# A change to a kernel

A Trainium2 kernel in raw Bass. Each change is traced through the code before it is run; then its result is given, and at the end why.

## The inputs

From the reference program:

~~~python
kernel_name = 'mk_macaron_d1_jaxref_r8_4f45bb'
~~~

The reference program's inputs, by name, type and shape:

~~~text
L0_attn_x: float32 [8, 1024, 128]
L0_attn_time_decay: float32 [128]
L0_attn_time_first: float32 [128]
L0_attn_time_mix_k: float32 [1, 1, 128]
L0_attn_time_mix_v: float32 [1, 1, 128]
L0_attn_time_mix_r: float32 [1, 1, 128]
L0_attn_Wk: float32 [128, 128]
L0_attn_Wv: float32 [128, 128]
L0_attn_Wr: float32 [128, 128]
L0_attn_Wo: float32 [128, 128]
L0_ffn_Wq: float32 [128, 512]
L0_ffn_Wkv: float32 [128, 1024]
L0_ffn_Ws: float32 [128, 8]
L0_ffn_Wo: float32 [8, 64, 128]
L0_ffn_bo: float32 [8, 128]
~~~

## The kernel

This version passes the check below. Parts that the changes do not touch are left out, as marked.

~~~python
from contextlib import ExitStack
import concourse.bass as bass
from concourse import mybir
F32 = mybir.dt.float32
F32R = mybir.dt.float32r
BF16 = mybir.dt.bfloat16
I32 = mybir.dt.int32
U32 = mybir.dt.uint32
ALU = mybir.AluOpType
ACT = mybir.ActivationFunctionType
AX = mybir.AxisListType
P = 128
NB, T, C = 8, 1024, 128
NT = T // P
H, DH, TOPK = 8, 64, 3
NS = (TOPK * T + H * (P - 1)) // P
SLOTS = NS * P
EPS = 1e-5
# ... lines 19 to 26 stand in the diff
    def done(self, ins):
        self.n += 1
        ins.then_inc(self.sem, 1)
    def wait(self):
        self.eng.wait_ge(self.sem, self.start + self.n)
        if self.passed is not None:
            self.eng.sem_inc(self.passed, 1)
    def link(self, ins):
        self.done(ins)
        self.wait()
class Tile:
    def __init__(self, t, least, half):
        self.t, self.least, self.par, self.same = t, least, least % 2, half
    def live(self):
        return 0 <= self.least < NS
class Step:
    def __init__(self, s, i=None):
        self.s, self.i = s, i
    def tile(self, c):
        t = self.s + c
        if self.i is None:
            return Tile(t, t, t // 2)
# ... lines 49 to 55 stand in the diff
                    step(Step(s + par, i))
            s = stop
# ... lines 58 to 61 left out
def build(nc, x_in, time_decay, time_first, mix_k, mix_v, mix_r, rk_w, rv_w, rr_w, ro_w,
          q_w, kv_w, s_w, o_w, o_b, out):
    ctx = ExitStack()
    with ctx:
        def sb(name, shape, dt=F32):
            return ctx.enter_context(nc.sbuf_tensor(name, shape, dt))
        def sem(name):
            return ctx.enter_context(nc.semaphore(name))
        x_slots = nc.dram_tensor("x_slots", (2 * SLOTS, C), F32, kind="Internal").ap()
        y_slots = nc.dram_tensor("y_slots", (2 * SLOTS, C), F32, kind="Internal").ap()
        x = sb("x", [P, NB * T])
        A_hi = sb("A_hi", [P, H * T], F32R)
        A_lo = sb("A_lo", [P, H * T], F32R)
# ... lines 75 to 89 stand in the diff
        ones = sb("ones", [P, P], BF16)
        lower = sb("lower", [P, H, H])
# ... lines 92 to 97 left out
        rden = sb("rden", [P, 2])
        stats = sb("stats", [P, NT, 6])
        mv = sb("mv", [P, NT, 2])
        rstd = sb("rstd", [P, 2, NT])
        powr = sb("powr", [P, NT])
# ... lines 103 to 108 stand in the diff
        slot_now = sb("slot_now", [P, TOPK, NT], U32)
        gate_next = sb("gate_next", [P, TOPK, NT])
# ... lines 111 to 117 stand in the diff
            n = 1
            for d in shape:
                n *= d
            names = "abc"[:len(shape)]
            v = work[:, at:at + n]
            at += n
            if len(shape) > 1:
# ... lines 125 to 145 stand in the diff
        assert at <= work.shape[1]
        def area(i, n=T):
            return work[:, i * (T + 2):i * (T + 2) + n]
        S = ctx.enter_context(nc.psum_tensor("S", [P, 2, T], F32))
# ... lines 150 to 158 stand in the diff
        cols_made, bias_made = sem("cols_made"), sem("bias_made")
        stats_made, mv_made, rstd_made, xn_made = sem("stats_made"), sem("mv_made"), sem("rstd_made"), sem("xn_made")
        xn_turned, xT_made = sem("xn_turned"), sem("xT_made")
        logits_made, eg_made, eg1_made, sg_made = sem("logits_made"), sem("eg_made"), sem("eg1_made"), sem("sg_made")
        mask_made, rank_made, rank_copied = sem("mask_made"), sem("rank_made"), sem("rank_copied")
        slots_made, scattered = sem("slots_made"), sem("scattered")
        a_made, a_hi_made, a_lo_made = sem("a_made"), sem("a_hi_made"), sem("a_lo_made")
        v_made, v_hi_made, v_lo_made = sem("v_made"), sem("v_hi_made"), sem("v_lo_made")
        xs_loaded = [sem(f"xs_loaded{i}") for i in range(2)]
# ... lines 168 to 189 stand in the diff
            run(NB - 1, NB - 1 + layer * NB, False)
        @block.sync
        def _(sp):
            for b in range(NB):
                sp.dma_start(x[:, b * T:(b + 1) * T].rearrange("p (n c) -> p n c", c=C),
                             x_in[b].rearrange("(n p) c -> p n c", p=P)).then_inc(loaded, 16)
            sp.dma_start(wq_raw, q_w).then_inc(loaded, 16)
            sp.dma_start(wk_raw, kv_w[:, 0:512]).then_inc(loaded, 16)
            sp.dma_start(wv[:, :], kv_w[:, 512:1024]).then_inc(loaded, 16)
            sp.dma_start(ws[:, :], s_w).then_inc(loaded, 16)
# ... lines 200 to 206 stand in the diff
                sp.dma_start(cols[:, i:i + 1], v.rearrange("(c o) -> c o", o=1)).then_inc(loaded, 16)
            for i, v in enumerate((mix_k, mix_v, mix_r)):
                sp.dma_start(cols[:, 2 + i:3 + i], v.rearrange("a b c -> c (a b)")).then_inc(loaded, 16)
# ... lines 210 to 216 stand in the diff
                def step(st):
                    a = st.tile(AHEAD + 1)
                    if a.live():
                        if a.least >= 2:
                            sp.wait_ge(xs_turned, f * NS + a.t - 1)
                        sp.dma_start(xs[:, a.par, :], x_slots[bass.ds(first + a.t * P, P), :]).then_inc(xs_loaded[a.par], 16)
# ... lines 223 to 231 left out
            for b in range(NB):
                sp.dma_start(out[b].rearrange("(n p) c -> p n c", p=P),
                             x[:, b * T:(b + 1) * T].rearrange("p (n c) -> p n c", c=C)).then_inc(stored, 16)
            sp.wait_ge(stored, 16 * NB)
        @block.gpsimd
        def _(pool):
            pool.memset(zeros, 0.0).then_inc(pool_setup, 1)
            pool.memset(ones_f, 1.0).then_inc(consts, 1)
            pool.memset(ones[:, :], 1.0).then_inc(consts, 1)
            pool.memset(powr[:, :], -0.5).then_inc(consts, 1)
# ... lines 242 to 248 stand in the diff
                               pattern=[[1, P]], channel_multiplier=-1).then_inc(consts, 1)
            pool.affine_select(out=lower[:, :, :], in_=ones_h, compare_op=ALU.is_gt, fill=0.0, base=0,
# ... lines 251 to 257 stand in the diff
                pool.wait_ge(mv_made, r + 1)
                pool.sem_inc(passed, 1)
                pool.tensor_scalar(rstd[:, 0, :], mv[:, :, 1], EPS, None, ALU.add).then_inc(pow_chain, 1)
                pool.wait_ge(pow_chain, r + 1)
                pool.tensor_tensor(rstd[:, 1, :], rstd[:, 0, :], powr[:, :], ALU.pow).then_inc(rstd_made, 1)
            def gates(b, f):
                ch = Chain(pool, gate_chain, f * GATE_CHAIN, passed)
                low = lower[:, :, :].unsqueeze(1).broadcast_to([P, NT, H, H])
                def total(src, tmp, dst):
                    ch.link(pool.tensor_tensor(tmp[..., 0:4], src[..., 0:4], src[..., 4:8], ALU.add))
                    ch.link(pool.tensor_tensor(tmp[..., 0:2], tmp[..., 0:2], tmp[..., 2:4], ALU.add))
                    ch.link(pool.tensor_tensor(dst, tmp[..., 0:1], tmp[..., 1:2], ALU.add))
                def by_head(i):
# ... lines 271 to 278 stand in the diff
                h_of = sg.unsqueeze(3).broadcast_to([P, NT, H, H])
                ch.link(pool.tensor_tensor(c1, g_of, h_of, ALU.subtract))
                ch.link(pool.tensor_scalar(c2, c1, 0.0, None, ALU.is_equal))
                ch.link(pool.tensor_tensor(c2, c2, low, ALU.mult))
                ch.link(pool.tensor_scalar(c1, c1, 0.0, None, ALU.is_gt))
# ... lines 284 to 295 stand in the diff
                m1, m2 = c1[:, 0], c2[:, 0]
                tiles, first_tile = nh[:, 0], nh[:, 1]
                ch.link(pool.tensor_tensor(m1, count, steps[:, :, :], ALU.subtract))
# ... lines 299 to 323 left out
            def prepare(b, f, r):
# ... lines 325 to 328 left out
                for j in range(TOPK):
                    for n in range(NT):
                        pool.indirect_dma_start(
                            out=x_slots, out_offset=bass.IndirectOffsetOnAxis(ap=slot_next[:, j, n:n + 1], axis=0),
                            in_=xn[:, n * C:(n + 1) * C], in_offset=None).then_inc(scattered, 16)
            def turn_over(f):
                ch = Chain(pool, add_chain, f * COMBINE)
                ch.done(pool.tensor_copy(slot_now[:, :, :], slot_next[:, :, :]))
                ch.link(pool.tensor_copy(gate_now[:, :, :], gate_next[:, :, :]))
            def combine(b, f):
# ... lines 339 to 359 stand in the diff
                f0 = layer * NB
                prepare(0, f0, 2 * layer * NB)
                turn_over(f0)
# ... lines 363 to 375 left out
        def _(act):
            act.wait_ge(w_turned, 1)
            act.activation(wqT.rearrange("p h c -> p (h c)"), S[0:DH, 0, :], ACT.Copy).then_inc(w_copied, 1)
            act.activation(wkT.rearrange("p h c -> p (h c)"), S[0:DH, 1, :], ACT.Copy).then_inc(w_copied, 1)
            act.activation(rw_T[:, :, :].rearrange("p a b -> p (a b)"), TP[:, 0:512], ACT.Copy).then_inc(w_copied, 1)
            act.wait_ge(g_made, 1)
# ... lines 382 to 389 stand in the diff
            def gate_exp(f):
                act.wait_ge(logits_made, f + 1)
                act.activation(eg, logit_ps, ACT.Exp, scale=-1.0).then_inc(eg_made, 1)
# ... lines 393 to 414 stand in the diff
                            if p.least >= 2:
                                act.wait_ge(o_made, f * NS + p.t - 1)
                            act.activation(pT_hi[:, p.par, i * 512:(i + 1) * 512], TP[:, i * 512:(i + 1) * 512],
# ... lines 418 to 440 stand in the diff
                            act.wait_ge(p_turned, (f * NS + e.t) * 2 - 2)
                        act.activation(probs[:, e.par, :], S[:, e.par, :], ACT.Exp, bias=mx[:, e.par:e.par + 1],
# ... lines 443 to 477 stand in the diff
                ins.then_inc(stats_made, 1)
                dve.wait_ge(stats_made, r + 1)
                dve.sem_inc(passed, 1)
                for n in range(NT):
                    ins = dve.bn_aggr(mv[:, n, :], stats[:, n, :])
                ins.then_inc(mv_made, 1)
            def norm_apply(b, r):
                dve.wait_ge(rstd_made, r + 1)
                for n in range(NT):
                    ins = dve.tensor_scalar(xn[:, n * C:(n + 1) * C], x[:, bass.ds(b * T + n * C, C)],
                                            mv[:, n, 0:1], rstd[:, 1, n:n + 1], ALU.subtract, ALU.mult)
                ins.then_inc(xn_made, 1)
            def gate_scores(f):
                dve.wait_ge(eg_made, f + 1)
# ... lines 492 to 521 stand in the diff
                            part = slice(i * 512, (i + 1) * 512)
                            dve.wait_ge(pT_hi_made, (f * NS + p.t) * 2 + (i + 1))
                            dve.tensor_tensor(pT_lo[:, p.par, part], TP[:, part], pT_hi[:, p.par, part].bitcast(F32),
                                              ALU.subtract).then_inc(pT_lo_made, 1)
                    a = st.tile(AHEAD)
                    if a.live():
                        dve.wait_ge(xs_hi_made, f * NS + a.t + 1)
                        dve.tensor_tensor(xs_lo[:, a.par, :], xT_ps, xs_hi[:, a.par, :].bitcast(F32),
                                          ALU.subtract).then_inc(xs_lo_made, 1)
                    m = st.tile(SCORED)
                    if m.live():
                        dve.wait_ge(s_made, f * NS + m.t + 1)
# ... lines 534 to 539 stand in the diff
                        norm_apply(b + 1, f + (layer * NB + 1))
                pipeline(dve, step, between)
            def ffn(layer):
# ... lines 543 to 548 stand in the diff
                norm_stats(b, r)
                norm_apply(b, r)
                ch = Chain(dve, wkv_chain, b * WKV_CHAIN)
                now, last = xT[:, 1:1 + T], xT[:, 0:T]
                dve.wait_ge(xT_made, r + 1)
                ch.link(dve.tensor_tensor(area(0), now, last, ALU.subtract))
# ... lines 555 to 566 stand in the diff
                ch.link(dve.tensor_tensor_scan(p_new, w.broadcast_to([P, T]), k, NEG_INF, ALU.add, ALU.max))
                dve.scalar_tensor_tensor(out=area(1), in0=p_old, scalar=w, in1=p_new,
                                         op0=ALU.add, op1=ALU.subtract).then_inc(arg_made, 1)
# ... lines 570 to 576 stand in the diff
                dve.memset(bb[:, 0:1], 0.0)
                ch.done(dve.tensor_tensor_scan(bb[:, 1:1 + T], area(1), area(2), 0.0, ALU.mult, ALU.add))
                ch.link(dve.tensor_tensor(tmp, area(2), v, ALU.mult))
# ... lines 580 to 589 stand in the diff
                dve.tensor_tensor(area(2), area(1), tmp, ALU.mult).then_inc(rw_made, 1)
                dve.wait_ge(ro_made, b + 1)
                xb = x[:, bass.ds(b * T, T)]
                dve.tensor_tensor(xb, TP[:, :], xb, ALU.add).then_inc(wkv_done, 1)
                dve.wait_ge(wkv_done, b + 1)
# ... lines 595 to 601 stand in the diff
            with dve.Fori(0, NB) as b:
                time_mix(b)
            ffn(1)
        @block.tensor
        def _(pe):
            pe.wait_ge(loaded, 16 * NLOAD)
            pe.wait_ge(consts, NCONST)
# ... lines 609 to 611 left out
            for i in range(4):
                ins = pe.transpose(TP[:, i * C:(i + 1) * C], rw_raw[:, i, :], ident[:, :])
            ins.then_inc(w_turned, 1)
            pe.wait_ge(w_copied, 3)
            for h in range(H):
# ... lines 617 to 623 stand in the diff
                    ins = pe.transpose(TP[:, n * P:(n + 1) * P], xn[:, n * C:(n + 1) * C], ident[:, :])
                ins.then_inc(xn_turned, 1)
            def xT_tile(n):
                return xT[:, 1 + n * P:1 + (n + 1) * P]
            def logits(f):
                for n in range(NT):
# ... lines 630 to 635 stand in the diff
                for d in range(1, NT):
                    pe.matmul(rank_ps[:, d * H:NT * H], ones[:, :], m[:, 0:(NT - d) * H], start=False,
                              stop=(d == NT - 1), skip_group_check=True)
# ... lines 639 to 679 stand in the diff
                            else:
                                pe.wait_ge(v_lo_made, (f + 1) * NT)
                            for n in range(4 * i, 4 * i + 4):
# ... lines 683 to 704 stand in the diff
                        if q.least >= 2:
                            pe.wait_ge(p_made, f * NS + q.t - 1)
                        else:
                            pe.wait_ge(a_lo_made, (f + 1) * H)
                        for n, (xx, A) in enumerate(((xs_hi, A_hi), (xs_lo, A_hi), (xs_hi, A_lo))):
                            for i in range(2):
                                ins = pe.matmul(S[:, q.par, i * 512:(i + 1) * 512], xx[:, q.par, :],
# ... lines 712 to 727 stand in the diff
                pipeline(pe, step, lambda s: None)
                pe.wait_ge(y_copied, (f + 1) * NS)
            def ffn(layer):
                f0, r0 = layer * NB, 2 * layer * NB
                turn(r0)
                pe.wait_ge(xT_made, r0 + 1)
                logits(f0)
# ... lines 735 to 740 stand in the diff
                turn(b + NB)
                for i, dst in enumerate((S[:, 0, :], S[:, 1, :], TP[:, :])):
                    pe.wait_ge(mixed, b * 3 + (i + 1))
                    for c in range(2):
                        ins = pe.matmul(dst[:, c * 512:(c + 1) * 512], rw_T[:, i, :], area(1 + i)[:, c * 512:(c + 1) * 512],
                                        start=True, stop=True)
                    ins.then_inc(kvr_made, 1)
                pe.wait_ge(rw_made, b + 1)
                for n in range(NT):
                    ins = pe.matmul(TP[:, n * C:(n + 1) * C], area(2)[:, n * P:(n + 1) * P], rw_T[:, 3, :],
# ... lines 751 to 769 left out
    for i, (shape, dtype) in enumerate(_OUTS):
# ... lines 771 to 776 left out
~~~

## The check

Each version is built for the chip and then run in the instruction-level simulator with its race detector on. The run must end, and the outputs must be finite and agree with the reference within bounds. A version can fail by a data race, a semaphore race, a deadlock, NaN or inf, wrong values, a read of memory that it has not written, or a refusal by the build. The simulator fills memory that was never written with NaN and refuses most reads of bytes that still belong to an earlier tile.

## Change 1, to the kernel above

~~~diff
--- before.py
+++ after.py
@@ -19,8 +19,10 @@
 NEG_INF = -1e38
 SCALE = DH ** -0.5
 GATE_CHAIN, WKV_CHAIN = 62, 13
-AHEAD, SCORED, BEHIND = 3, 2, 3
-LN_STEP, TURN_STEP, LOGIT_STEP, RANK_STEP = 12, 12, 13, 21
+WORK = 6336
+AHEAD, SCORED, BEHIND = 3, 2, 2
+LN_STEP, TURN_STEP, LOGIT_STEP, RANK_STEP, KEY_STEP = 8, 8, 9, 15, NS - SCORED
+VALUE_TILES = {-3: (0, 1, 2), -2: (3, 4, 5), -1: (6, 7)}
 class Chain:
     def __init__(self, eng, sem, start, passed=None):
         self.eng, self.sem, self.start, self.passed, self.n = eng, sem, start, passed, 0
@@ -49,7 +51,7 @@
         return Tile(self.i * 2 + t, t, self.i + t // 2)
 def pipeline(eng, step, between):
     s = -AHEAD
-    for stop, looped in ((6, 0), (12, 1), (14, 0), (20, 1), (22, 0), (26, 1), (NS + BEHIND, 0)):
+    for stop, looped in ((10, 0), (14, 1), (16, 0), (26, 1), (NS + BEHIND, 0)):
         if looped:
             with eng.Fori(0, (stop - s) // 2) as i:
                 for par in range(2):
@@ -75,15 +77,16 @@
         V = sb("V", [P, H, NT, 2, DH], F32R)
         xn = sb("xn", [P, NT * C])
         xT = sb("xT", [P, 1 + T])
-        pT_hi = sb("pT_hi", [P, 2, T], F32R)
-        pT_lo = sb("pT_lo", [P, 2, T], F32R)
+        pT = sb("pT", [P, 2, 2, T], F32R)
+        V_now = sb("V_now", [P, 2, NT * 2 * DH], F32R)
+        pT_hi, pT_lo = pT[:, :, 0, :], pT[:, :, 1, :]
         xs_hi = sb("xs_hi", [P, 2, P], F32R)
         xs_lo = sb("xs_lo", [P, 2, P], F32R)
         GT = sb("GT", [P, H, C])
         wv = sb("wv", [P, H * DH])
         wo = sb("wo", [P, H * C])
-        bias = sb("bias", [33, H * C], F32R)
-        ones33 = sb("ones33", [33, P], F32R)
+        bias = sb("bias", [NT * H, T])
+        gT = sb("gT", [NT * H, P])
         ws = sb("ws", [P, H])
         ident = sb("ident", [P, P])
         tri = sb("tri", [P, P], BF16)
@@ -103,6 +106,9 @@
         mask_b = sb("mask_b", [P, NT, H], BF16)
         ranks_sb = sb("ranks_sb", [P, NT * H + H])
         nh = sb("nh", [P, 4, H])
+        eg = sb("eg", [P, NT * H])[:, :]
+        sg = sb("sg", [P, NT, H])[:, :, :]
+        dense = sb("dense", [P, NT * H])
         flip = sb("flip", [P, 1])
         slot_f = sb("slot_f", [P, TOPK, NT])
         slot_next = sb("slot_next", [P, TOPK, NT], U32)
@@ -111,7 +117,7 @@
         gate_now = sb("gate_now", [P, TOPK, NT])
         head_next = sb("head_next", [1, 32], I32)
         head_of = sb("head_of", [1, 2 * 32], I32)
-        work = sb("work", [P, 8 * (T + 2)])
+        work = sb("work", [P, WORK])
         at = 0
         def take(*shape):
             nonlocal at
@@ -125,21 +131,18 @@
                 v = v.rearrange(f"p ({' '.join(names)}) -> p {' '.join(names)}", **dict(zip(names, shape)))
             return v
         probs = take(2, T)
-        y_got = take(TOPK, NT, C)
+        y_got = take(2, T)
         cmp1 = take(NT, H, H)
         cmp2 = take(NT, H, H)
-        small = take(8, NT * H)
-        o_sb = take(2, 2 * DH)
+        small = take(7, NT * H)
         oT = take(2, P)
         xs = take(2, C)
         y_sb = take(2, C)
-        eg = take(NT * H)
-        sg = take(NT, H)
-        assert at <= work.shape[1]
+        assert at <= work.shape[1], at
         at = 0
         wq_raw, wk_raw = take(512), take(512)
         wqT, wkT = take(H, C)[0:DH], take(H, C)[0:DH]
-        zeros = take(NS * C)
+        zeros = take(C)
         rw_raw = take(4, C)
         ones_f, ones_h, iota_f = take(P), take(H, H), take(32 * H // 4 * 4)
         iota_i = iota_f.bitcast(I32)
@@ -150,9 +153,9 @@
         TP = ctx.enter_context(nc.psum_tensor("TP", [P, T], F32))
         OB = ctx.enter_context(nc.psum_tensor("OB", [P, 512], F32))
         MB = ctx.enter_context(nc.psum_tensor("MB", [P, 512], F32))
-        xT_ps, oT_ps, y_ps = MB[:, 0:128], MB[:, 128:256], MB[:, 256:384]
+        xT_ps, y_ps, gT_ps = MB[:, 0:128], MB[:, 128:256], MB[0:NT * H, 256:384]
         logit_ps, rank_ps, count_ps = MB[:, 384:448], MB[:, 384:448], MB[:, 448:456]
-        o_ps = OB[:, 0:2 * DH]
+        o_ps = OB[:, 0:2 * P]
         loaded, zeroed, consts, pool_setup = sem("loaded"), sem("zeroed"), sem("consts"), sem("pool_setup")
         w_turned, w_copied = sem("w_turned"), sem("w_copied")
         g_made, g_copied = sem("g_made"), sem("g_copied")
@@ -168,22 +171,31 @@
         xs_turned, xs_hi_made, xs_lo_made = sem("xs_turned"), sem("xs_hi_made"), sem("xs_lo_made")
         s_made, max_made, p_made = sem("s_made"), sem("max_made"), sem("p_made")
         p_turned, pT_hi_made, pT_lo_made = sem("p_turned"), sem("pT_hi_made"), sem("pT_lo_made")
-        o_made, rden_made, o_normed = sem("o_made"), sem("rden_made"), sem("o_normed")
-        o_turned, oT_copied, y_made, y_copied = sem("o_turned"), sem("oT_copied"), sem("y_made"), sem("y_copied")
+        v_now_made, o_made, rden_made, oT_made = sem("v_now_made"), sem("o_made"), sem("rden_made"), sem("oT_made")
+        oT_half, y_made, y_copied = sem("oT_half"), sem("y_made"), sem("y_copied")
+        dense_made, gT_turned, gT_made, b_made, b_added = (sem("dense_made"), sem("gT_turned"), sem("gT_made"),
+                                                           sem("b_made"), sem("b_added"))
         y_stored = [sem(f"y_stored{i}") for i in range(2)]
-        y_gathered, ffn_done = sem("y_gathered"), sem("ffn_done")
-        mixed, kvr_made, kvr_copied = sem("mixed"), sem("kvr_made"), sem("kvr_copied")
+        y_gathered, ffn_done = [sem(f"y_gathered{j}") for j in range(TOPK)], sem("ffn_done")
+        mixed, kvr_made, r_exp_made = sem("mixed"), sem("kvr_made"), sem("r_exp_made")
         arg_made, exp_made, rw_made, ro_made, wkv_done = (sem("arg_made"), sem("exp_made"), sem("rw_made"),
                                                           sem("ro_made"), sem("wkv_done"))
         gate_chain, wkv_chain, add_chain, pow_chain = (sem("gate_chain"), sem("wkv_chain"), sem("add_chain"),
                                                        sem("pow_chain"))
         stored = sem("stored")
         passed = sem("passed")
-        NCONST = 14
-        NLOAD = NB + 7 + 4 + 5
+        NCONST = 13
+        NLOAD = NB + 6 + 4 + 5
         NDMA = TOPK * NT * 16
-        COMBINE = 6
+        COMBINE = 8
         block = ctx.enter_context(nc.Block())
+        V_all = V[:, :, :, :, :].rearrange("p h n a d -> p (h n a d)")
+        def head_on(eng, b, t):
+            return nc.values_load(head_of[0:1, bass.ds((b % 2) * 32 + t, 1)], engines=[eng.engine], min_val=0, max_val=H - 1,
+                                  skip_runtime_bounds_check_because="it counts the heads that start no later than the "
+                                  "tile, less one: head 0 always does, and there are H")
+        def key_heads(s):
+            return range(2 * (s - KEY_STEP), 2 * (s - KEY_STEP) + 2)
         def runs(eng, layer, run):
             with eng.Fori(0, NB - 1) as b:
                 run(b, b + layer * NB, True)
@@ -200,7 +212,9 @@
             for i in range(2):
                 sp.dma_start(wo[i * DH:(i + 1) * DH, :].rearrange("d (h e) -> d h e", h=H),
                              o_w.rearrange("h d e -> d h e")).then_inc(loaded, 16)
-            sp.dma_start(xT[0:1, 1:1 + T], o_b.rearrange("(o h) e -> o (h e)", o=1)).then_inc(loaded, 16)
+            sp.wait_ge(bias_made, 1)
+            for n in range(NT):
+                sp.dma_start(bias[n * H:(n + 1) * H, n * C:(n + 1) * C], o_b).then_inc(bias_made, 16)
             for i, w in enumerate((rk_w, rv_w, rr_w, ro_w)):
                 sp.dma_start(rw_raw[:, i, :], w).then_inc(loaded, 16)
             for i, v in enumerate((time_decay, time_first)):
@@ -210,7 +224,7 @@
             sp.wait_ge(pool_setup, 1)
             for half in (x_slots[0:SLOTS], x_slots[SLOTS:2 * SLOTS], y_slots[SLOTS:2 * SLOTS]):
                 sp.dma_start(half.rearrange("(n p) c -> p n c", p=P),
-                             zeros.rearrange("p (n c) -> p n c", c=C)).then_inc(zeroed, 16)
+                             zeros.unsqueeze(1).broadcast_to([P, NS, C])).then_inc(zeroed, 16)
             def run(b, f, _):
                 first = (b % 2) * SLOTS
                 sp.wait_ge(scattered, (f + 1) * NDMA)
@@ -242,7 +256,7 @@
             pool.memset(xT[:, 0:1], 0.0).then_inc(consts, 1)
             pool.memset(ones_h, 1.0).then_inc(consts, 1)
             pool.memset(flip[:, :], float(SLOTS)).then_inc(consts, 1)
-            pool.wait_ge(consts, 7)
+            pool.wait_ge(consts, 6)
             pool.affine_select(out=ident[:, :], in_=ones_f, compare_op=ALU.is_equal, fill=0.0, base=0,
                                pattern=[[-1, P]], channel_multiplier=1).then_inc(consts, 1)
             pool.affine_select(out=tri[:, :], in_=ones[:, :], compare_op=ALU.is_gt, fill=0.0, base=0,
@@ -251,7 +265,7 @@
                                pattern=[[1, H], [-1, H]], channel_multiplier=0).then_inc(consts, 1)
             pool.iota(iota_i[:, 0:H * H], [[0, H], [P, H]], base=0, channel_multiplier=0).then_inc(consts, 1)
             pool.iota(iota_i[:, H * H:H * H + 32], [[1, 32]], base=0, channel_multiplier=0).then_inc(consts, 1)
-            pool.wait_ge(consts, 12)
+            pool.wait_ge(consts, 11)
             pool.tensor_copy(steps[:, :, :].rearrange("p a b -> p (a b)"), iota_i[:, 0:H * H]).then_inc(consts, 1)
             pool.tensor_copy(tile_no[:, :], iota_i[0:1, H * H:H * H + 32]).then_inc(consts, 1)
             def root(r):
@@ -271,8 +285,9 @@
                     return small[:, i, :].rearrange("p (n h) -> p n h", h=H)
                 c1 = cmp1
                 c2 = cmp2
-                before, mask, chosen_before, slot, sel, pick, weight, tmp8 = (by_head(i) for i in range(8))
-                not_chosen, half = sel, before
+                before, mask, chosen_before, slot, sel, pick, weight = (by_head(i) for i in range(7))
+                not_chosen, half, tmp8 = sel, before, cmp1[:, :, 0, :]
+                dense_w = dense[:, :].rearrange("p (n h) -> p n h", h=H)
                 pool.wait_ge(sg_made, f + 1)
                 pool.sem_inc(passed, 1)
                 g_of = sg.unsqueeze(2).broadcast_to([P, NT, H, H])
@@ -284,12 +299,13 @@
                 ch.link(pool.tensor_tensor(c1, c1, c2, ALU.add))
                 total(c1, c2, before.unsqueeze(3))
                 ch.link(pool.tensor_scalar(mask, before, float(TOPK), None, ALU.is_lt))
+                ch.link(pool.tensor_scalar(half, sg, 0.5, None, ALU.mult))
+                pool.tensor_tensor(dense_w, mask, half, ALU.mult).then_inc(dense_made, 1)
                 pool.tensor_copy(mask_b[:, :, :], mask).then_inc(mask_made, 1)
                 ch.link(pool.tensor_tensor(c1, mask.unsqueeze(2).broadcast_to([P, NT, H, H]), low, ALU.mult))
                 total(c1, c2, chosen_before.unsqueeze(3))
                 ch.link(pool.tensor_scalar(not_chosen, mask, -float(H), float(H), ALU.mult, ALU.add))
                 ch.link(pool.tensor_tensor(chosen_before, chosen_before, not_chosen, ALU.add))
-                ch.link(pool.tensor_scalar(half, sg, 0.5, None, ALU.mult))
                 pool.wait_ge(rank_copied, f + 1)
                 pool.sem_inc(passed, 1)
                 count = ranks_sb[:, NT * H:].unsqueeze(2).broadcast_to([P, H, H])
@@ -339,21 +355,25 @@
                 pool.wait_ge(y_stored[0], (f + 1) * (16 * 16))
                 pool.wait_ge(y_stored[1], (f + 1) * (15 * 16))
                 pool.sem_inc(passed, 1)
-                for j in range(TOPK):
+                xb = x[:, bass.ds(b * T, T)]
+                ch = Chain(pool, add_chain, f * COMBINE + 2, passed)
+                def gather(j):
                     for n in range(NT):
                         pool.indirect_dma_start(
-                            out=y_got[:, j, n, :], out_offset=None, in_=y_slots,
-                            in_offset=bass.IndirectOffsetOnAxis(ap=slot_now[:, j, n:n + 1], axis=0)).then_inc(y_gathered, 16)
-                ch = Chain(pool, add_chain, f * COMBINE + 2)
-                pool.wait_ge(y_gathered, (f + 1) * NDMA)
-                g = gate_now[:, :, :].rearrange("p j n -> p (j n)").unsqueeze(2).broadcast_to([P, TOPK * NT, C])
-                yy = work[:, 2 * T:5 * T].rearrange("p (m c) -> p m c", c=C)
-                ch.link(pool.tensor_tensor(yy, yy, g, ALU.mult))
-                y0, y1, y2 = (work[:, (2 + j) * T:(3 + j) * T] for j in range(TOPK))
-                ch.link(pool.tensor_tensor(y0, y0, y1, ALU.add))
-                ch.link(pool.tensor_tensor(y0, y0, y2, ALU.add))
-                xb = x[:, bass.ds(b * T, T)]
-                ch.link(pool.tensor_tensor(xb, xb, y0, ALU.add))
+                            out=y_got[:, j % 2, n * C:(n + 1) * C], out_offset=None, in_=y_slots,
+                            in_offset=bass.IndirectOffsetOnAxis(ap=slot_now[:, j, n:n + 1], axis=0)).then_inc(y_gathered[j], 16)
+                gather(0)
+                gather(1)
+                pool.wait_ge(b_added, f + 1)
+                for j in range(TOPK):
+                    y = y_got[:, j % 2, :].rearrange("p (n c) -> p n c", c=C)
+                    pool.wait_ge(y_gathered[j], (f + 1) * (NT * 16))
+                    g = gate_now[:, j, :].unsqueeze(2).broadcast_to([P, NT, C])
+                    ch.link(pool.tensor_tensor(y, y, g, ALU.mult))
+                    ch.link(pool.tensor_tensor(xb, xb, y_got[:, j % 2, :], ALU.add))
+                    if j + 2 < TOPK:
+                        pool.sem_inc(passed, 1)
+                        gather(j + 2)
                 assert ch.n == COMBINE - 2
                 pool.sem_inc(ffn_done, 1)
             def ffn(layer):
@@ -382,8 +402,6 @@
             act.activation(GT[:, :, :].rearrange("p h c -> p (h c)"), S[:, 0, :], ACT.Copy, scale=SCALE).then_inc(g_copied, 1)
             act.wait_ge(loaded, 16 * NLOAD)
             act.activation(cols[:, 5:6], cols[:, 0:1], ACT.Exp).then_inc(cols_made, 1)
-            act.wait_ge(bias_made, 1)
-            act.activation(bias[0:1, :], xT[0:1, 1:1 + T], ACT.Copy).then_inc(bias_made, 1)
             def transpose_out(r):
                 act.wait_ge(xn_turned, r + 1)
                 act.activation(xT[:, 1:1 + T], TP[:, :], ACT.Copy).then_inc(xT_made, 1)
@@ -393,22 +411,23 @@
             def rank_copy(f):
                 act.wait_ge(rank_made, f + 1)
                 act.activation(ranks_sb[:, :], MB[:, 384:456], ACT.Copy).then_inc(rank_copied, 1)
-            def keys_values(f):
-                for h in range(H):
+            def keys(f, heads):
+                for h in heads:
                     act.wait_ge(a_made, f * H + (h + 1))
                     act.activation(A_hi[:, h * T:(h + 1) * T], S[:, h % 2, :], ACT.Copy).then_inc(a_hi_made, 1)
-                for n in range(NT):
+            def values(f, tiles):
+                for n in tiles:
                     act.wait_ge(v_made, f * NT + (n + 1))
                     act.activation(V[:, :, n, 0, :], TP[:, (n % 2) * 512:(n % 2) * 512 + 512].rearrange("p (h d) -> p h d", h=H),
                                    ACT.Copy).then_inc(v_hi_made, 1)
+            def weights_turned_out(f):
+                act.wait_ge(gT_turned, f + 1)
+                act.activation(gT[:, :], gT_ps, ACT.Copy).then_inc(gT_made, 1)
             def run(layer, b, f, more):
-                keys_values(f)
+                act.wait_ge(slots_made, f + 1)
+                act.sem_inc(passed, 1)
                 def step(st):
-                    y = st.tile(-BEHIND)
-                    if y.live():
-                        act.wait_ge(o_turned, f * NS + y.t + 1)
-                        act.activation(oT[:, y.par, :], oT_ps, ACT.Copy).then_inc(oT_copied, 1)
-                    p = st.tile(0)
+                    a, e, p, y = (st.tile(c) for c in (AHEAD, SCORED, 0, -BEHIND))
                     if p.live():
                         for i in range(2):
                             act.wait_ge(p_turned, (f * NS + p.t) * 2 + (i + 1))
@@ -418,23 +437,26 @@
                                            ACT.Copy).then_inc(pT_hi_made, 1)
                     if y.live():
                         act.wait_ge(y_made, f * NS + y.t + 1)
-                        a = st.tile(AHEAD)
+                        act.wait_ge(rden_made, f * NS + y.t + 1)
                         if a.live():
                             act.wait_ge(xs_turned, f * NS + a.t + 1)
                         if more and st.s == LOGIT_STEP:
                             gate_exp(f + 1)
                         if more and st.s == RANK_STEP:
                             rank_copy(f + 1)
+                            weights_turned_out(f + 1)
                         if y.least >= 2:
                             act.wait_ge(y_stored[y.par], (f * (16 - y.par) + y.same) * 16)
-                        act.activation(y_sb[:, y.par, :], y_ps, ACT.Copy).then_inc(y_copied, 1)
-                    a = st.tile(AHEAD)
+                        act.activation(y_sb[:, y.par, :], y_ps, ACT.Copy, scale=rden[:, y.par:y.par + 1]).then_inc(y_copied, 1)
                     if a.live():
                         act.wait_ge(xs_turned, f * NS + a.t + 1)
                         if a.least >= 2:
                             act.wait_ge(s_made, f * NS + a.t - 1)
                         act.activation(xs_hi[:, a.par, :], xT_ps, ACT.Copy).then_inc(xs_hi_made, 1)
-                    e = st.tile(SCORED)
+                    if p.live():
+                        in_V = act.snap(head_on(act, b, p.t) * (NT * 2 * DH))
+                        act.activation(V_now[:, p.par, :], V_all[:, bass.ds(in_V, NT * 2 * DH)].bitcast(F32),
+                                       ACT.Copy).then_inc(v_now_made, 1)
                     if e.live():
                         act.wait_ge(max_made, f * NS + e.t + 1)
                         if e.least >= 2:
@@ -443,35 +465,35 @@
                                        accum_out=den[:, bass.ds(e.t, 1)]).then_inc(p_made, 1)
                     if more and st.s == TURN_STEP:
                         transpose_out(f + (layer * NB + 1))
+                    if st.s in VALUE_TILES:
+                        values(f, VALUE_TILES[st.s])
+                    if more and st.i is None and st.s >= KEY_STEP:
+                        keys(f + 1, key_heads(st.s))
                 pipeline(act, step, lambda s: None)
             def ffn(layer):
                 f0 = layer * NB
                 transpose_out(2 * layer * NB)
                 gate_exp(f0)
                 rank_copy(f0)
+                weights_turned_out(f0)
+                keys(f0, range(H))
                 runs(act, layer, lambda b, f, more: run(layer, b, f, more))
             ffn(0)
             with act.Fori(0, NB) as b:
                 transpose_out(b + NB)
-                for i, (dst, src) in enumerate(((area(4), S[:, 0, :]), (area(5), S[:, 1, :]))):
-                    act.wait_ge(kvr_made, b * 3 + (i + 1))
-                    act.activation(dst, src, ACT.Copy).then_inc(kvr_copied, 1)
                 act.wait_ge(kvr_made, b * 3 + 3)
-                act.activation(xT[:, 1:1 + T], TP[:, :], ACT.Exp, scale=-1.0).then_inc(kvr_copied, 1)
-                for i, a in enumerate((1, 2, 3, 6)):
+                act.activation(xT[:, 1:1 + T], TP[:, :], ACT.Exp, scale=-1.0).then_inc(r_exp_made, 1)
+                for i, a in enumerate((1, 2, 3, 4)):
                     act.wait_ge(arg_made, b * 4 + (i + 1))
                     act.activation(area(a), area(a), ACT.Exp).then_inc(exp_made, 1)
             ffn(1)
         @block.vector
         def _(dve):
-            dve.memset(ones33[:, :].bitcast(F32), 1.0).then_inc(consts, 1)
-            dve.memset(bias[:, :].bitcast(F32), 0.0).then_inc(bias_made, 1)
+            dve.memset(bias[:, :], 0.0).then_inc(bias_made, 1)
             dve.wait_ge(cols_made, 1)
             dve.wait_ge(consts, NCONST)
             dve.tensor_scalar(cols[:, 5:6], cols[:, 5:6], -1.0, None, ALU.mult).then_inc(cols_made, 1)
             dve.wait_ge(cols_made, 2)
-            dve.wait_ge(bias_made, 2)
-            dve.tensor_tensor(bias[32:33, :], xT[0:1, 1:1 + T], bias[0:1, :].bitcast(F32), ALU.subtract).then_inc(bias_made, 1)
             def norm_stats(b, r):
                 for n in range(NT):
                     ins = dve.bn_stats(stats[:, n, :], x[:, bass.ds(b * T + n * C, C)])
@@ -492,30 +514,34 @@
                 dve.tensor_scalar(eg, eg, 1.0, None, ALU.add).then_inc(eg1_made, 1)
                 dve.wait_ge(eg1_made, f + 1)
                 dve.reciprocal(sg.rearrange("p n h -> p (n h)"), eg).then_inc(sg_made, 1)
-            def keys_values(f):
-                for h in range(H):
+            def keys(f, heads):
+                for h in heads:
                     dve.wait_ge(a_hi_made, f * H + (h + 1))
                     dve.tensor_tensor(A_lo[:, h * T:(h + 1) * T], S[:, h % 2, :],
                                       A_hi[:, h * T:(h + 1) * T].bitcast(F32), ALU.subtract).then_inc(a_lo_made, 1)
-                for n in range(NT):
+            def values(f, tiles):
+                for n in tiles:
                     dve.wait_ge(v_hi_made, f * NT + (n + 1))
                     dve.tensor_tensor(V[:, :, n, 1, :], TP[:, (n % 2) * 512:(n % 2) * 512 + 512].rearrange("p (h d) -> p h d", h=H),
                                       V[:, :, n, 0, :].bitcast(F32), ALU.subtract).then_inc(v_lo_made, 1)
+            def add_bias(b, f):
+                dve.wait_ge(b_made, f + 1)
+                xb = x[:, bass.ds(b * T, T)]
+                dve.tensor_tensor(xb, TP[:, :], xb, ALU.add).then_inc(b_added, 1)
             def run(layer, b, f, more):
                 if more:
                     norm_stats(b + 1, f + (layer * NB + 1))
-                keys_values(f)
                 def step(st):
-                    o = st.tile(-2)
+                    o = st.tile(-BEHIND)
                     if o.live():
                         dve.wait_ge(p_made, f * NS + o.t + 1)
+                        if o.least >= 2:
+                            dve.wait_ge(y_copied, f * NS + o.t - 1)
                         dve.reciprocal(rden[:, o.par:o.par + 1], den[:, bass.ds(o.t, 1)]).then_inc(rden_made, 1)
-                        dve.wait_ge(rden_made, f * NS + o.t + 1)
                         dve.wait_ge(o_made, f * NS + o.t + 1)
-                        if o.least >= 2:
-                            dve.wait_ge(o_turned, f * NS + o.t - 1)
-                        dve.tensor_scalar(o_sb[:, o.par, :], o_ps, rden[:, o.par:o.par + 1], None,
-                                          ALU.mult).then_inc(o_normed, 1)
+                        dve.tensor_copy(oT[:, o.par, :], o_ps[:, 0:P]).then_inc(oT_half, 1)
+                        dve.wait_ge(oT_half, f * NS + o.t + 1)
+                        dve.tensor_tensor(oT[:, o.par, :], o_ps[:, P:2 * P], oT[:, o.par, :], ALU.add).then_inc(oT_made, 1)
                     p = st.tile(0)
                     if p.live():
                         for i in range(2):
@@ -534,6 +560,12 @@
                         dve.tensor_reduce(mx[:, m.par:m.par + 1], S[:, m.par, :], AX.X, ALU.max, negate=True).then_inc(max_made, 1)
                     if more and st.s == LOGIT_STEP:
                         gate_scores(f + 1)
+                    if more and st.s == RANK_STEP:
+                        add_bias(b + 1, f + 1)
+                    if st.s in VALUE_TILES:
+                        values(f, VALUE_TILES[st.s])
+                    if more and st.i is None and st.s >= KEY_STEP:
+                        keys(f + 1, key_heads(st.s))
                 def between(s):
                     if more and s == LN_STEP:
                         dve.wait_ge(scattered, (f + 1) * NDMA)
@@ -543,6 +575,8 @@
                 norm_stats(0, 2 * layer * NB)
                 norm_apply(0, 2 * layer * NB)
                 gate_scores(layer * NB)
+                add_bias(0, layer * NB)
+                keys(layer * NB, range(H))
                 runs(dve, layer, lambda b, f, more: run(layer, b, f, more))
             def time_mix(b):
                 r = b + NB
@@ -555,12 +589,12 @@
                 for i in range(3):
                     dve.scalar_tensor_tensor(out=area(1 + i), in0=area(0), scalar=cols[:, 2 + i:3 + i], in1=last,
                                              op0=ALU.mult, op1=ALU.add).then_inc(mixed, 1)
-                k, v = area(4), area(5)
-                pp, aa, bb = area(0, T + 1), area(7, T + 1), area(4, T + 1)
+                k, v = S[:, 0, :], S[:, 1, :]
+                pp, aa, bb = area(0, T + 1), area(5, T + 1), area(0, T + 1)
                 p_new, p_old = pp[:, 1:1 + T], pp[:, 0:T]
                 tmp, e_r = xn[:, :], xT[:, 1:1 + T]
                 w, u = cols[:, 5:6], cols[:, 1:2]
-                dve.wait_ge(kvr_copied, b * 3 + 3)
+                dve.wait_ge(kvr_made, b * 3 + 2)
                 dve.wait_ge(mixed, b * 3 + 3)
                 dve.memset(pp[:, 0:1], NEG_INF)
                 dve.memset(aa[:, 0:1], 0.0)
@@ -570,7 +604,7 @@
                 dve.tensor_tensor(area(2), k, p_new, ALU.subtract).then_inc(arg_made, 1)
                 ch.link(dve.scalar_tensor_tensor(out=tmp, in0=k, scalar=u, in1=p_old, op0=ALU.add, op1=ALU.max))
                 dve.tensor_tensor(area(3), p_old, tmp, ALU.subtract).then_inc(arg_made, 1)
-                dve.scalar_tensor_tensor(out=area(6), in0=k, scalar=u, in1=tmp,
+                dve.scalar_tensor_tensor(out=area(4), in0=k, scalar=u, in1=tmp,
                                          op0=ALU.add, op1=ALU.subtract).then_inc(arg_made, 1)
                 dve.wait_ge(exp_made, b * 4 + 2)
                 dve.wait_ge(arg_made, b * 4 + 4)
@@ -580,10 +614,11 @@
                 ch.link(dve.tensor_tensor_scan(aa[:, 1:1 + T], area(1), tmp, 0.0, ALU.mult, ALU.add))
                 dve.wait_ge(exp_made, b * 4 + 4)
                 ch.done(dve.tensor_tensor(area(1), area(3), aa[:, 0:T], ALU.mult))
-                ch.done(dve.tensor_tensor(area(2), area(6), v, ALU.mult))
+                ch.done(dve.tensor_tensor(area(2), area(4), v, ALU.mult))
                 ch.link(dve.tensor_tensor(tmp, area(3), bb[:, 0:T], ALU.mult))
                 ch.done(dve.tensor_tensor(area(1), area(1), area(2), ALU.add))
-                ch.link(dve.tensor_tensor(tmp, tmp, area(6), ALU.add))
+                ch.link(dve.tensor_tensor(tmp, tmp, area(4), ALU.add))
+                dve.wait_ge(r_exp_made, b + 1)
                 ch.link(dve.scalar_tensor_tensor(out=tmp, in0=e_r, scalar=1.0, in1=tmp, op0=ALU.add, op1=ALU.mult))
                 ch.link(dve.reciprocal(tmp, tmp))
                 assert ch.n == WKV_CHAIN, ch.n
@@ -595,7 +630,6 @@
             dve.wait_ge(cols_made, 2)
             dve.wait_ge(loaded, 16 * NLOAD)
             dve.wait_ge(zeroed, 48)
-            dve.wait_ge(bias_made, 3)
             dve.wait_ge(g_copied, 1)
             ffn(0)
             dve.wait_ge(ffn_done, NB)
@@ -617,7 +651,7 @@
                 ins = pe.matmul(S[:, 0, h * C:(h + 1) * C], wkT[:, h, :], wqT[:, h, :], start=True, stop=True)
             ins.then_inc(g_made, 1)
             pe.wait_ge(g_copied, 1)
-            pe.wait_ge(bias_made, 3)
+            pe.wait_ge(bias_made, 1 + NT * 16)
             def turn(r):
                 pe.wait_ge(xn_made, r + 1)
                 for n in range(NT):
@@ -630,6 +664,9 @@
                     ins = pe.matmul(logit_ps[:, n * H:(n + 1) * H], xT_tile(n), ws[:, :], start=True, stop=True)
                 ins.then_inc(logits_made, 1)
             def ranks(f):
+                pe.wait_ge(dense_made, f + 1)
+                pe.sem_inc(passed, 1)
+                pe.transpose(gT_ps, dense[:, :], ident[:, :]).then_inc(gT_turned, 1)
                 pe.wait_ge(mask_made, f + 1)
                 m = mask_b[:, :, :].rearrange("p n h -> p (n h)")
                 pe.matmul(rank_ps, tri[:, :], m, start=True, stop=False, skip_group_check=True)
@@ -639,41 +676,37 @@
                 for n in range(NT):
                     ins = pe.matmul(count_ps, ones[:, :], mask_b[:, n, :], start=(n == 0), stop=(n == NT - 1))
                 ins.then_inc(rank_made, 1)
-            def keys_values(f):
-                for h in range(H):
+            def biases(f):
+                pe.wait_ge(gT_made, f + 1)
+                for i in range(2):
+                    ins = pe.matmul(TP[:, i * 512:(i + 1) * 512], gT[:, :], bias[:, i * 512:(i + 1) * 512], start=True, stop=True)
+                ins.then_inc(b_made, 1)
+            def keys(f, heads):
+                for h in heads:
                     if h >= 2:
                         pe.wait_ge(a_lo_made, f * H + (h - 1))
                     for i in range(2):
                         ins = pe.matmul(S[:, h % 2, i * 512:(i + 1) * 512], GT[:, h, :],
                                         xT[:, 1 + i * 512:1 + (i + 1) * 512], start=True, stop=True)
                     ins.then_inc(a_made, 1)
-                for n in range(NT):
+            def values(f, tiles):
+                for n in tiles:
                     if n >= 2:
                         pe.wait_ge(v_lo_made, f * NT + (n - 1))
                     pe.matmul(TP[:, (n % 2) * 512:(n % 2) * 512 + 512], xT_tile(n), wv[:, :],
                               start=True, stop=True).then_inc(v_made, 1)
-            def head(b, t):
-                return nc.values_load(head_of[0:1, bass.ds((b % 2) * 32 + t, 1)], engines=[pe.engine], min_val=0, max_val=H - 1,
-                                      skip_runtime_bounds_check_because="it counts the heads that start no later than the "
-                                      "tile, less one: head 0 always does, and there are H")
             def run(layer, b, f, more):
                 r = f + (layer * NB + 1)
-                keys_values(f)
                 pe.wait_ge(slots_made, f + 1)
                 pe.sem_inc(passed, 1)
                 def step(st):
                     a, q, p, o, y = (st.tile(c) for c in (AHEAD, SCORED, 0, -1, -BEHIND))
-                    if y.live():
-                        pe.wait_ge(o_normed, f * NS + y.t + 1)
-                        if y.least >= 1:
-                            pe.wait_ge(y_copied, f * NS + y.t)
-                        if a.least - 1 < NS:
-                            pe.wait_ge(xs_lo_made, f * NS + a.t)
-                        pe.transpose(oT_ps, o_sb[:, y.par, :], ident[:, :]).then_inc(o_turned, 1)
                     if p.live():
                         pe.wait_ge(p_made, f * NS + p.t + 1)
                         if more and st.s == TURN_STEP + 1:
                             pe.wait_ge(xT_made, r + 1)
+                        if more and st.s == RANK_STEP + 1:
+                            pe.wait_ge(b_added, f + 2)
                         for i in range(2):
                             if p.least >= 1:
                                 pe.wait_ge(pT_lo_made, (f * NS + p.t) * 2 + (i - 1))
@@ -683,22 +716,23 @@
                                 ins = pe.transpose(TP[:, n * P:(n + 1) * P], probs[:, p.par, n * P:(n + 1) * P], ident[:, :])
                             ins.then_inc(p_turned, 1)
                     if y.live():
-                        in_wo = pe.snap(head(b, y.t) * C)
+                        in_wo = pe.snap(head_on(pe, b, y.t) * C)
                     if q.live():
-                        in_A = pe.snap(head(b, q.t) * T)
+                        in_A = pe.snap(head_on(pe, b, q.t) * T)
                     if y.live():
-                        pe.wait_ge(oT_copied, f * NS + y.t + 1)
+                        pe.wait_ge(oT_made, f * NS + y.t + 1)
+                        if y.least >= 1:
+                            pe.wait_ge(y_copied, f * NS + y.t)
+                    if a.least >= 1 and a.least <= NS:
+                        pe.wait_ge(xs_lo_made, f * NS + a.t)
                     if more and st.s == LOGIT_STEP:
                         logits(f + 1)
                     if more and st.s == RANK_STEP:
                         ranks(f + 1)
                     if y.live():
-                        pe.matmul(y_ps, oT[:, y.par, :], wo[:, bass.ds(in_wo, C)], start=True, stop=False)
-                        pe.matmul(y_ps, ones33[:, :], bias[:, bass.ds(in_wo, C)], start=False, stop=True).then_inc(y_made, 1)
+                        pe.matmul(y_ps, oT[:, y.par, :], wo[:, bass.ds(in_wo, C)], start=True, stop=True).then_inc(y_made, 1)
                     if a.live():
                         pe.wait_ge(xs_loaded[a.par], (f * (16 - a.par) + a.same + 1) * 16)
-                        if a.least >= 1 and not y.live():
-                            pe.wait_ge(xs_lo_made, f * NS + a.t)
                         pe.transpose(xT_ps, xs[:, a.par, :], ident[:, :]).then_inc(xs_turned, 1)
                     if q.live():
                         pe.wait_ge(xs_lo_made, f * NS + q.t + 1)
@@ -712,16 +746,21 @@
                                                 A[:, bass.ds(in_A + i * 512, 512)], start=(n == 0), stop=(n == 2))
                         ins.then_inc(s_made, 1)
                     if o.live():
-                        in_V = pe.snap(head(b, o.t) * (NT * 2 * DH))
                         pe.wait_ge(pT_lo_made, (f * NS + o.t) * 2 + 2)
+                        pe.wait_ge(v_now_made, f * NS + o.t + 1)
                         if o.least >= 1:
-                            pe.wait_ge(o_normed, f * NS + o.t)
-                        Vf = V[:, :, :, :, :].rearrange("p h n a d -> p (h n a d)")
-                        for i, pT in enumerate((pT_hi, pT_lo)):
-                            for n in range(NT):
-                                ins = pe.matmul(o_ps, pT[:, o.par, n * P:(n + 1) * P], Vf[:, bass.ds(in_V + n * 2 * DH, 2 * DH)],
-                                                start=(i == 0 and n == 0), stop=(i == 1 and n == NT - 1))
+                            pe.wait_ge(oT_made, f * NS + o.t)
+                        for n in range(NT):
+                            ins = pe.matmul(o_ps, V_now[:, o.par, n * 2 * DH:(n + 1) * 2 * DH], pT[:, o.par, :, n * P:(n + 1) * P],
+                                            start=(n == 0), stop=(n == NT - 1))
                         ins.then_inc(o_made, 1)
+                    if st.s in VALUE_TILES:
+                        values(f, VALUE_TILES[st.s])
+                    if more and st.i is None and st.s >= KEY_STEP:
+                        keys(f + 1, key_heads(st.s))
+                    if more and st.s == RANK_STEP:
+                        pe.wait_ge(pT_lo_made, (f * NS + (RANK_STEP + 1)) * 2)
+                        biases(f + 1)
                     if more and st.s == TURN_STEP:
                         pe.wait_ge(pT_lo_made, (f * NS + (TURN_STEP + 1)) * 2)
                         turn(r)
@@ -735,6 +774,9 @@
                 pe.wait_ge(eg_made, f0 + 1)
                 ranks(f0)
                 pe.wait_ge(rank_copied, f0 + 1)
+                biases(f0)
+                pe.wait_ge(b_added, f0 + 1)
+                keys(f0, range(H))
                 runs(pe, layer, lambda b, f, more: run(layer, b, f, more))
             ffn(0)
             with pe.Fori(0, NB) as b:
~~~

### Trace

1. The diff in order.
- Constants: WORK 6336, BEHIND 2, new LN/TURN/LOGIT/RANK/KEY steps, VALUE_TILES.
- `pipeline`: new loop splits.
- Tensors: pT joined, V_now, gT, dense, bias [64, T]; ones33 removed; eg/sg out of `work`.
- `work`: y_got two slots, small 7, o_sb removed, zeros C wide.
- PSUM views: gT_ps in MB, o_ps 256 wide in OB.
- Semaphores: v_now_made, oT_half, oT_made, the dense/gT/b group, per-j y_gathered, r_exp_made; kvr_copied removed.
- sync: bias loads, broadcast zeros.
- gpsimd: counts 6 and 11, dense_w, tmp8 in cmp1, gather in three parts.
- scalar: keys and values moved into steps, V_now copy, y scaled by rden; k and v copies dropped.
- vector: oT from two halves, add_bias, time_mix reads k, v from S; areas 4 and 5 reused, aliasing pp and bb.
- tensor: dense transpose, biases into TP, keys at the tail of the run, values at its head, swapped o matmul.

2. Sizes. NS = (3072 + 1016)//128 = 31. `take` sums: 2048 + 2048 + 512 + 512 + 448 + 256 + 256 + 256 = 6336 = WORK. The highest mix area is `area(5, T + 1)`, ending at 5130 + 1025 = 6155, so it fits.

3. Constants. Pool waits at consts 6: the ones33 memset was one of the former seven, and the following thresholds fall by one (11, 13). NLOAD drops one for o_b, which now goes to bias_made: 1 + 8·16 = 129, and `pe.wait_ge(bias_made, 1 + NT * 16)` matches. The two bases of COMBINE: turn_over makes 2, three gathers make 6, total 8. GATE_CHAIN keeps its link count, because the half link only moved.

4. Pipeline splits. From s = -3: plain to 10, looped 10..13, plain 14, 15, looped 16..25, plain 26..32. RANK_STEP 15, LOGIT_STEP 9, TURN_STEP 8 and 9 are all plain. Looped trip counts are 2 and 5. KEY_STEP = 29, giving steps 29, 30, 31, 32 and heads 0..7. The count closes.

5. New o matmul. Stationary V_now columns are hi|lo in DH halves, 128 in all; moving pT is [128, 2, 128], 256 columns. Output is [2·DH, 256], one bank. DVE adds `o_ps[:, P:2 * P]` to oT, with one PSUM input. Partitions 0..63 and 64..127 meet the doubled wo, so the sum contracts correctly. rden is applied per slot partition of y_ps, where it belongs. No conflict of shape.

6. Does MB survive logits at step 9? PE waits `y_copied >= f*31 + 7` and `xs_lo_made` for the previous tile before logits; ACT runs gate_exp after y_made and xs_turned of that step. Those waits keep PE and readers apart. The dense transpose at step 15 comes after the same waits, and gT is copied after rank_copy, before the y copy that the next step awaits. Closes.

7. Are biases in TP safe at step 15? PE waits `pT_lo_made >= (f*31 + 16)*2`, that is, tile 15 complete, and step 16 waits `b_added, f + 2`. In the looped form `st.s == RANK_STEP + 1` tests s = 16; Step(s + par, i) carries s = 16 for par 0, so it is emitted in each trip, where f + 2 is already met. Closes.

8. Keys at the tail: which S half does head 0 write? In `keys`, `h % 2` = 0 and the wait stands behind `if h >= 2`, so head 0 writes S[:, 0, :] unguarded except by earlier waits in step 29. Who last used S[:, 0, :]? Tile 30, par 0, scored at s = 28; its maximum is taken by DVE at step 28 and its exponential by ACT at step 28: `act.activation(probs[:, e.par, :], S[:, e.par, :], ACT.Exp, ...)`, which brings p_made to f*31 + 31.

9. Is that exponential awaited? PE waits in step 29, in order:
- `p_made >= f*31 + 30`: tile 29 only, one short of tile 30.
- `pT_lo_made` up to (f*31 + 29)*2: tile 28.
- `oT_made >= f*31 + 28`: DVE's step 29, after its max of tile 30; DVE there asked only p_made f*31 + 28 and o_made.
- `y_copied >= f*31 + 27`: tile 26, copied in ACT step 28 before the exponential.
- for o.t = 28: `pT_lo_made` (f*31 + 28)*2 + 2, `v_now_made >= f*31 + 29`, the V_now copy that ACT issues immediately before the exponential of tile 30, and `oT_made >= f*31 + 28`.
None follows the exponential of tile 30. So the maximum is ordered by DVE's oT_made, but the ACT read of S[:, 0, :] and the PE write of head 0 are unordered. The Trainium skill's PSUM page says a TensorE write against a ScalarE read on one bank and quadrant is a collision. In the former code keys came after the whole pipeline, whose step 30 waits p_made f*31 + 31; that guard went with the move. This occurs at the tail of b = 0 in ffn(0).

10. Head 1 in the same step writes S[:, 1, :], last read by tile 29's exponential, which p_made f*31 + 30 covers. A_hi and A_lo are overwritten only after a_made, which PE raises after its last scoring matmul. Those close.

11. time_mix. DVE formerly waited `kvr_copied, b * 3 + 3`, hence the third product. Now `kvr_made, b * 3 + 2`. PE's i = 2 matmul reads area(3) and raises kvr_made to b*3 + 3. DVE writes area(3) in `dve.tensor_tensor(area(3), p_old, tmp, ALU.subtract)`, before its first wait on exp_made; the ch.link waits concern DVE alone. Nothing orders that write after PE's read of area(3). A second unordered pair, this time in SBUF; areas 1 and 2 are covered by +2.

12. pp and bb share area(0). The bb memset follows `arg_made, b * 4 + 4`, after every read of p_new and p_old. v_hi to V: values of tile 0..2 at s = -3, before V_now at s = 0; the previous V_now reads are ordered ahead of them by ACT's wait on `v_made`, which PE raises after its own wait on `v_now_made` for tile 30, and DVE waits v_hi_made. No further finding.

13. Weighing. Waits are all reachable in the orders traced, so no deadlock is indicated, and values would mostly come out right on lucky timing. The step 29 conflict exists on every schedule as a missing order, and comes first in the run; the area(3) one follows in the mixing block. The forecast is that the detector reports unordered accesses, most likely the S bank pair first.

Verdict before the run: it fails with a data race (chance of passing: 8 in 100).

### Result

The version failed with a data race.

~~~text
PsumBankConflict: PSUM bank conflict (core 0): PE WRITE(S) and the earlier Activation READ(S) both use PSUM bank 0, partitions 0-31, and nothing orders them: the earlier instruction is Activation instruction #205 and engine PE is only synchronized with Activation instructions through #204.
Prior Instruction I-4281 : ACT Activation wait:S[p_turned]>=R[Activation_tmp_4278] out=[dt.float32@work_set:[[6336, 128], [1, 1024]], dt.float32@den_set+30:[[32, 128], [1, 1]]] in=[dt.float32@S_set:[[2048, 128], [1, 1024]], dt.float32@mx_set:[[2, 128], [1, 1]], 1, 0] func=ActivationFunctionType.Exp  update:S[p_made]++1
Current Instruction I-11838 :  PE Matmult out=[dt.float32@S_set:[[2048, 128], [1, 512]]] in=[dt.float32@xT_set+1:[[1025, 128], [1, 512]], dt.float32@GT_set:[[1024, 128], [1, 128]]] start_tensor_calc=True stop_tensor_calc=True tile_size=(128, 128) tile_position=(0, 0) 
~~~

## Trying a fix

Step 9 of the trace found this fault. The earlier Activation #205, reading S bank 0, is that Exp with `den_set+30`, so tile 30; the PE write uses `GT_set` and `xT_set+1`, so it is head 0 of `keys`, while PE is synchronized only through #204. Step 11's `area(3)` slip is mended too.

~~~diff
--- before.py
+++ after.py
@@ -595,5 +595,5 @@
                 tmp, e_r = xn[:, :], xT[:, 1:1 + T]
                 w, u = cols[:, 5:6], cols[:, 1:2]
-                dve.wait_ge(kvr_made, b * 3 + 2)
+                dve.wait_ge(kvr_made, b * 3 + 3)
                 dve.wait_ge(mixed, b * 3 + 3)
                 dve.memset(pp[:, 0:1], NEG_INF)
@@ -758,4 +758,5 @@
                         values(f, VALUE_TILES[st.s])
                     if more and st.i is None and st.s >= KEY_STEP:
+                        pe.wait_ge(p_made, (f + 1) * NS)
                         keys(f + 1, key_heads(st.s))
                     if more and st.s == RANK_STEP:
~~~

Waiting for `p_made` at `(f + 1) * NS` puts head 0 after the exponential of tile 30, whose own inputs come from PE's step 28 or earlier, so no cycle forms. Waiting for `b * 3 + 3` puts the write of `area(3)` after PE's third product, which needs only the already made `mixed`. No count or space total moves. The remaining risk is a later fault hidden so far, perhaps in the gates or aliases of left-out lines. Chance of passing: 77 in 100.

The patched version passed the check.

The run confirms that the reported pair is ordered and that the check finds nothing further; the patched version was not run on a chip. The `p_made` wait cures the fault; head 1, issued behind head 0, is held by it too, though its own half of `S` is already free. The `kvr_made` hunk, untested alone, orders more than needed: it holds the first scan behind the third product, where a wait just before `area(3)` is written would do.

## Why change 1 failed

The rule comes from the Trainium skill's PSUM page: a TensorE write and a ScalarE read in one bank and quadrant must be ordered. Before the change, the last `p_made` wait of the pipeline stood ahead of all keys of the next run. A chip would be exposed too, when the two overlap: collision error, wrong reads, or overwritten scores.

The trace in hindsight. Steps 8 and 9 decided it, and they hold but for one "only" in step 9: before that `oT_made`, DVE also waits for `y_copied` at `f*31 + 26`. That is tile 25's copy in ACT's step 27, so it does not cover the exponential either.

Step 7 is false in "emitted in each trip, where f + 2 is already met". In the first trip of the loop over 16 to 25 it need not be met, and there the `b_added` wait is what holds PE off TP until `add_bias` has read it. Only later trips are sure to find it met. The conclusion that TP is safe stands.

The second fault, in step 11, was shown by no run. The printed code supports it, and the patched version does not have it, since it waits for `kvr_made, b * 3 + 3` before writing `area(3)`.

To carry over. When work that reuses a buffer, in PSUM or in SBUF, moves from after a software pipeline into its last steps, compare the last consumer's semaphore count with what the writing engine has awaited at that point, directly or through another engine, reader engine by reader engine. A wait on an instruction issued just before the reader does not cover the reader.
